# A change to a kernel

A Trainium2 kernel in Tile. Each change is traced through the code before it is run; then its result is given, and at the end why.

## The inputs

From the reference program:

~~~python
kernel_name = 'mk_seq_preln_d1_jaxref_r4_2fe606'
~~~

The reference program's inputs, by name, type and shape:

~~~text
L0_attn_hidden_states: float32 [1, 4096, 1024]
L0_attn_in_proj_w: float32 [1024, 4096]
L0_attn_conv_w: float32 [2048, 4]
L0_attn_conv_b: float32 [2048]
L0_attn_x_proj_w: float32 [96, 2048]
L0_attn_dt_proj_w: float32 [2048, 64]
L0_attn_dt_bias: float32 [2048]
L0_attn_A_log: float32 [2048, 16]
L0_attn_D_param: float32 [2048]
L0_attn_out_proj_w: float32 [1024, 2048]
L0_attn_dt_ln_w: float32 [64]
L0_attn_B_ln_w: float32 [16]
L0_attn_C_ln_w: float32 [16]
L0_ffn_q_scales: float32 [1024, 32]
L0_ffn_q_vals: int32 [1024, 32, 32]
L0_ffn_bias: float32 [1024]
~~~

## The kernel

This version passes the check below.

~~~python
import itertools
import math
from contextlib import ExitStack
from functools import partial
import concourse.bass as bass
import concourse.tile as tile
from concourse import mybir
from concourse.masks import make_identity
from concourse._compat import with_exitstack
F32 = mybir.dt.float32
F32R = mybir.dt.float32r
I32 = mybir.dt.int32
AF = mybir.ActivationFunctionType
ALU = mybir.AluOpType
AX = mybir.AxisListType
PSUM = bass.MemoryType.PSUM
DRAM = bass.MemoryType.DRAM
P = 128
TC = 512
TS = 256
BIG = 1e28
LAG = 32
PREP_N = 2
EPI_N = 0
PRE = 3
X_DELAY = 2
X_DELAY_LAST = 3
R_DELAY = 2
O_LAG = 2
B_AHEAD = 2
E_AHEAD = 1
TABLES = "natural_log_exp_and_others"
CAP = 16.0
MM = 213.0
TP = 107.0
@with_exitstack
def mamba_ffn_kernel(ctx, tc, hs, in_w, conv_w, conv_b, xp_w, dt_w, dt_b, a_log, d_par, out_w,
                     dt_ln, b_ln, c_ln, q_scales, q_vals, f_bias, out):
    nc = tc.nc
    _, L, H = hs.shape
    DIN = conv_w.shape[0]
    N = a_log.shape[1]
    R = dt_w.shape[1]
    E = R + 2 * N
    KT = H // P
    ND = DIN // P
    NG = ND // 4
    NHB = H // P
    NTS = TS // P
    sizes = [TC] * (L // TC)
    osizes = [TC] * (L // TC - 1) + [TS] * 2
    starts = [sum(sizes[:i]) for i in range(len(sizes))]
    ostarts = [sum(osizes[:i]) for i in range(len(osizes))]
    NOC = len(osizes)
    NCH = len(sizes)
    hs = hs[0]
    out = out[0]
    def pool(name, bufs, **kw):
        return ctx.enter_context(tc.tile_pool(name=name, bufs=bufs, **kw))
    cst = pool("cst", 1)
    actp = pool("actp", 23)
    wp = pool("wp", 4)
    rows = pool("rows", 4)
    prep = pool("prep", 2)
    smp = pool("smp", 2)
    cio = pool("cio", 4)
    dtp = pool("dtp", 2)
    up = pool("up", 2)
    hp = pool("hp", 6)
    bcp = pool("bcp", 8)
    tmp = pool("tmp", 4)
    ldp = pool("ldp", 2)
    rp = pool("rp", 2)
    ps_a = pool("ps_a", 2, space=PSUM)
    ps_y = pool("ps_y", 1, space=PSUM)
    ps_d = pool("ps_d", 3, space=PSUM)
    dr = pool("dr", 1, space=DRAM)
    def dense(name):
        return ps_d.tile([P, TC], F32, tag="dense", name=name)
    nc.scalar.preload_act_table_set(TABLES)
    ident = cst.tile([P, P], F32, name="ident")
    make_identity(nc, ident)
    mhalf = cst.tile([P, 16], F32, name="mhalf")
    nc.vector.memset(mhalf, -0.5)
    def dtile(name, shape):
        return dr.tile(shape, F32, name=name)
    wi_s = [[dtile(f"wi{m}_{q}", [P, 2, 4, P]) for q in range(2)] for m in range(2 * ND)]
    wo_s = [[[dtile(f"wo{b}_{h}_{q}", [P, 2, 4, P]) for q in range(2)] for h in range(2)] for b in range(NHB)]
    wf_s = [[dtile(f"wf{b}_{q}", [P, 2, 4, P]) for q in range(2)] for b in range(NHB)]
    xp_s = [dtile(f"xp{g}", [P, 4, E]) for g in range(NG)]
    dtw_s = [dtile(f"dtw{g}", [P, 4, 2, P]) for g in range(NG)]
    xc_s = [[dtile(f"xc{c}_{g}", [P, 4, sizes[c]]) for g in range(NG)] for c in range(NCH)]
    sz_s = [[dtile(f"sz{c}_{g}", [P, 4, sizes[c]]) for g in range(NG)] for c in range(NCH)]
    y_s = [[dtile(f"y{c}_{g}", [P, 4, osizes[c]]) for g in range(NG)] for c in range(NOC)]
    b_s = [dtile(f"b{c}", [2 * N, sizes[c]]) for c in range(NCH)]
    b0_s = [[dtile(f"b0{c}_{s}", [N]) for s in range(sizes[c] // TS)] for c in range(NCH)]
    o_s = [[dtile(f"o{c}_{b}", [P, osizes[c]]) for b in range(NHB)] for c in range(NOC)]
    x1b_s = [dtile(f"x1b{c}", [osizes[c], H]) for c in range(NOC)]
    def split(hi, lo, src):
        with tc.high_priority(1000):
            nc.scalar.copy(hi, src)
            nc.vector.tensor_tensor(lo, src, hi.bitcast(F32), ALU.subtract)
    def prep_xp():
        raw = rows.tile([P, 1024], F32, tag="row", name="xraw")
        for k in range(DIN // 1024):
            if k:
                raw = rows.tile([P, 1024], F32, tag="row", name="xraw")
            nc.sync.dma_start(raw[:E], xp_w[:, k * 1024:(k + 1) * 1024])
            for q in range(2):
                ps = dense("xpps")
                for i in range(4):
                    nc.tensor.transpose(ps[:, i * P:i * P + E], raw[:E, (q * 4 + i) * P:(q * 4 + i + 1) * P],
                                        ident[:E, :E])
                xw = cio.tile([P, TC], F32, tag="cio", name="xw")[:, :4 * E].rearrange("p (a b) -> p a b", b=E)
                nc.scalar.copy(xw, ps.rearrange("p (a b) -> p a b", b=P)[:, :, :E])
                nc.sync.dma_start(xp_s[k * 2 + q], xw)
                yield 4 * TP
    def prep_dtw():
        for q in range(ND // 4):
            raw = cio.tile([P, 4, P], F32, tag="cio", name="dtraw")
            src = dt_w[q * 512:(q + 1) * 512].rearrange("(a p) r -> p a r", p=P)
            nc.sync.dma_start(raw[:, :, 0:R], src)
            nc.sync.dma_start(raw[:, :, R:2 * R], src)
            ps = dense("dtps")
            for i in range(4):
                nc.tensor.transpose(ps[:, i * P:(i + 1) * P], raw[:, i, :], ident)
            hi = cio.tile([P, 4, P], F32R, tag="cio", name="dthi")
            lo = cio.tile([P, 4, P], F32R, tag="cio", name="dtlo")
            split(hi, lo, ps.rearrange("p (a b) -> p a b", b=P))
            nc.sync.dma_start(dtw_s[q][:, :, 0, :], hi.bitcast(F32))
            nc.sync.dma_start(dtw_s[q][:, :, 1, :], lo.bitcast(F32))
            yield 4 * TP
    wcount = [0, False]
    def wtile(name):
        wcount[0] += 1
        if wcount[1] and wcount[0] % 2:
            return hp.tile([P, 2, 4, P], F32R, tag="h", name=name)
        return wp.tile([P, 2, 4, P], F32R, tag="w", name=name)
    def prep_out_w():
        for b in range(NHB):
            for h in range(2):
                raw = rows.tile([P, 1024], F32, tag="row", name="oraw")
                nc.sync.dma_start(raw, out_w[b * P:(b + 1) * P, h * 1024:(h + 1) * 1024])
                for q in range(2):
                    w = wtile("owt")
                    ps = dense("ops")
                    for i in range(4):
                        nc.tensor.transpose(ps[:, i * P:(i + 1) * P], raw[:, (q * 4 + i) * P:(q * 4 + i + 1) * P], ident)
                    split(w[:, 0], w[:, 1], ps.rearrange("p (a b) -> p a b", b=P))
                    nc.sync.dma_start(wo_s[b][h][q], w.bitcast(F32))
                yield 8 * TP
    def prep_ffn_w():
        for b in range(NHB):
            qi = rows.tile([P, 1024], I32, tag="row", name="qi")
            nc.sync.dma_start(qi, q_vals[b * P:(b + 1) * P].rearrange("p a b -> p (a b)"))
            sc = smp.tile([P, 32], F32, tag="sc", name="qs")
            nc.sync.dma_start(sc, q_scales[b * P:(b + 1) * P])
            raw = rows.tile([P, 1024], F32, tag="row", name="wraw")
            nc.vector.tensor_scalar(raw, qi, -128.0, None, ALU.add)
            r3 = raw.rearrange("p (a b) -> p a b", b=32)
            nc.vector.tensor_tensor(r3, r3, sc.unsqueeze(2).to_broadcast([P, 32, 32]), ALU.mult)
            for q in range(2):
                w = wtile("fwt")
                ps = dense("fps")
                for i in range(4):
                    nc.tensor.transpose(ps[:, i * P:(i + 1) * P], raw[:, (q * 4 + i) * P:(q * 4 + i + 1) * P], ident)
                split(w[:, 0], w[:, 1], ps.rearrange("p (a b) -> p a b", b=P))
                nc.sync.dma_start(wf_s[b][q], w.bitcast(F32))
            yield 8 * TP
    def normalize(row):
        st = smp.tile([P, 2, 6], F32, tag="st", name="st")
        for k in range(2):
            nc.vector.bn_stats(st[:, k], row[:, k * 512:(k + 1) * 512])
        mv = smp.tile([P, 2], F32, tag="mv", name="mv")
        nc.vector.bn_aggr(mv, st.rearrange("p a b -> p (a b)"))
        rs = smp.tile([P, 1], F32, tag="rs", name="rs")
        nc.gpsimd.tensor_scalar(rs, mv[:, 1:2], 1e-5, None, ALU.add)
        nc.gpsimd.tensor_tensor(rs, rs, mhalf[:, 0:1], ALU.pow)
        nm = smp.tile([P, 1], F32, tag="nm", name="nm")
        nc.gpsimd.tensor_scalar(nm, mv[:, 0:1], rs, -1.0, ALU.mult, ALU.mult)
        nc.scalar.activation(row, row, AF.Identity, scale=rs, bias=nm)
    def norm_transpose(src_rows):
        rw = []
        nt = src_rows.shape[0] // P
        for tb in range(nt):
            if id(src_rows) in last_x:
                row = last_x[id(src_rows)][:, tb, :]
            else:
                row = rows.tile([P, H], F32, tag="row", name="row")
                nc.sync.dma_start(row, src_rows[tb * P:(tb + 1) * P, :])
            normalize(row)
            rw.append(row)
        act = []
        yield act
        for k in range(KT):
            ps = dense("nps")[:, :nt * P]
            for tb in range(nt):
                nc.tensor.transpose(ps[:, tb * P:(tb + 1) * P], rw[tb][:, k * P:(k + 1) * P], ident)
            a = act_pair("nh", nt * P)
            split(a[0], a[1], ps)
            act.append(a)
            yield nt * TP
    norms = {}
    last_y = {}
    last_x = {}
    writes = {}
    norm_it = {}
    def start(kind, c):
        assert kind == "x" or writes[id(x1b_s[c])] == NHB
        src = hs[starts[c]:starts[c] + sizes[c], :] if kind == "x" else x1b_s[c]
        it = norm_transpose(src)
        norms[kind, c] = (next(it), it)
        side.insert(0, [1, itertools.islice(it, PRE)])
    def finish(kind, c):
        if (kind, c) not in norms:
            if kind == "f" and writes.get(id(x1b_s[c]), 0) < NHB:
                yield from flush()
            start(kind, c)
        act, it = norms.pop((kind, c))
        norm_it[id(act)] = it
        return act
    def act_pair(name, sz):
        t = actp.tile([P, TC], F32R, tag="act", name=name)
        if 2 * sz <= TC:
            return t[:, :sz], t[:, sz:2 * sz]
        return t[:, :sz], actp.tile([P, TC], F32R, tag="act", name=name)[:, :sz]
    def side_step():
        while side:
            v = next(side[0][1], None)
            if v is not None:
                yield v
                return
            side.pop(0)
    def drain():
        while side:
            yield from side_step()
    later = []
    side = []
    def flush():
        while later:
            yield later.pop(0)[1]()
    def product(ps, w, act):
        for k in range(KT):
            if k == 4:
                for e in later:
                    e[0] -= 1
                for e in [e for e in later if e[0] <= 0]:
                    later.remove(e)
                    yield e[1]()
            if k == 2 and side:
                for _ in range(side[0][0]):
                    yield from side_step()
            while len(act) < KT:
                yield next(norm_it[id(act)])
            hi, lo = act[k]
            wk = w[k // 4]
            nc.tensor.matmul(ps, wk[:, 0, k % 4, :], hi, start=(k == 0), stop=False)
            nc.tensor.matmul(ps, wk[:, 0, k % 4, :], lo, start=False, stop=False)
            nc.tensor.matmul(ps, wk[:, 1, k % 4, :], hi, start=False, stop=(k == KT - 1))
            yield 3 * MM * hi.shape[-1] / TC
    def load_w(src):
        w = []
        for q in range(2):
            w.append(wtile("wt"))
            nc.sync.dma_start(w[q].bitcast(F32), src[q])
        return w
    def load_wi(c, m):
        if c > 0:
            return load_w(wi_s[m])
        if m < ND:
            raw = hp.tile([P, KT, P], F32, tag="h", name="wiraw")
        else:
            raw = rows.tile([P, KT, P], F32, tag="row", name="wiraw")
        nc.sync.dma_start(raw, in_w[:, m * P:(m + 1) * P].rearrange("(k p) m -> p k m", p=P))
        w = []
        for q in range(2):
            w.append(wtile("wi"))
            split(w[q][:, 0], w[q][:, 1], raw[:, q * 4:q * 4 + 4, :])
            nc.sync.dma_start(wi_s[m][q], w[q].bitcast(F32))
        return w
    def silu(pre):
        s = nc.scalar.activation(pre, pre, AF.Silu)
        p = nc.scalar.preload_act_table_set(TABLES)
        tc.add_manual_dep(p.ins, s.ins.name, mybir.DependencyInfo(mybir.DependencyClass.NoSync,
                          mybir.DependencyReason.DATA), reason="tables follow silu")
    ctx_c = [dict() for _ in range(NCH)]
    done_marks = set()
    def gen_x(c, mixed, nxt=None):
        t0, sz = starts[c], sizes[c]
        nt = sz // P
        act = yield from finish("x", c)
        ctx_c[c]["xn"] = act
        ssm = smp.tile([P, TC // P, E], F32, tag="ssm", name="ssm", bufs=1)[:, :nt]
        corr = smp.tile([P, ND, 3], F32, tag="corr", name="corr")
        part = smp.tile([P, ND, 3], F32, tag="part", name="part")
        nc.gpsimd.tensor_tensor(corr, halo, cw[:, :, 0:1].to_broadcast([P, ND, 3]), ALU.mult)
        for k in (1, 2):
            q = part[:, :, 0:3 - k]
            nc.gpsimd.tensor_tensor(q, halo[:, :, k:3], cw[:, :, k:k + 1].to_broadcast([P, ND, 3 - k]), ALU.mult)
            nc.gpsimd.tensor_tensor(corr[:, :, 0:3 - k], corr[:, :, 0:3 - k], q, ALU.add)
        nx = 2 if mixed else 4
        for p in range(ND // nx):
            if nxt and p == ND // nx - 1 - (PRE + 3) // 4:
                start(*nxt)
            pre = prep.tile([P, 4, TC], F32, tag="pre", name="pre")[:, :, :sz]
            for i in range(4):
                j = i // 2 if mixed else i
                m = p * nx + j
                if mixed and i % 2:
                    yield from z_tile(c, m, act, pre[:, nx + j, :])
                    continue
                w = load_wi(c, m)
                ps = dense("ips")[:, :sz]
                yield from product(ps, w, act)
                with tc.high_priority(1000):
                    t = pre[:, j, :]
                    nc.scalar.activation(t, ps, AF.Identity, scale=cw[:, m, 3:4], bias=cb[:, m:m + 1])
                    for k in (2, 1, 0):
                        o = t[:, 3 - k:]
                        nc.vector.scalar_tensor_tensor(o, ps[:, 0:sz - 3 + k], cw[:, m, k:k + 1], o, ALU.mult, ALU.add)
                    nc.vector.tensor_copy(halo[:, m, :], ps[:, sz - 3:sz])
            nc.gpsimd.tensor_tensor(pre[:, 0:nx, 0:3], pre[:, 0:nx, 0:3], corr[:, p * nx:(p + 1) * nx, :], ALU.add)
            silu(pre)
            g, h = divmod(p * nx, 4)
            nc.sync.dma_start(xc_s[c][g][:, h:h + nx, :], pre[:, 0:nx, :])
            if mixed:
                nc.sync.dma_start(sz_s[c][g][:, h:h + nx, :], pre[:, nx:, :])
                done_marks.add(("z", c, g, h))
            later.append([X_DELAY if p < ND // nx - 1 else X_DELAY_LAST, partial(x_proj, c, p * nx, nx, pre, ssm)])
        later.append([X_DELAY_LAST, partial(rms_norms, c, ssm)])
    def x_proj(c, m, nx, pre, ssm):
        xw = []
        for j in range(0, nx, 2):
            xw.append(smp.tile([P, 2, E], F32, tag="xw", name="xwl"))
            nc.sync.dma_start(xw[-1], xp_s[m // 4][:, (m + j) % 4:(m + j) % 4 + 2])
        nt = sizes[c] // P
        ps = dense("xps")
        for tb in range(nt):
            for j in range(nx):
                nc.tensor.matmul(ps[:, tb * E:(tb + 1) * E], pre[:, j, tb * P:(tb + 1) * P], xw[j // 2][:, j % 2, :],
                                 start=(j == 0), stop=(j == nx - 1))
        v = ps[:, :nt * E].rearrange("p (a b) -> p a b", b=E)
        with tc.high_priority(1000):
            if m == 0:
                nc.vector.tensor_copy(ssm, v)
            else:
                nc.vector.tensor_tensor(ssm, v, ssm, ALU.add)
        return nx * nt * MM
    def rms_norms(c, ssm):
        sz = sizes[c]
        nt = sz // P
        sq = cio.tile([P, TC], F32, tag="cio", name="sq")[:, :nt * E].rearrange("p (a b) -> p a b", b=E)
        nc.scalar.activation(sq, ssm, AF.Square)
        ms = smp.tile([P, 3, TC // P], F32, tag="ms", name="ms")[:, :, :nt]
        for i, (a, b) in enumerate(((0, R), (R, R + N), (R + N, E))):
            nc.vector.tensor_reduce(ms[:, i, :], sq[:, :, a:b], AX.X, ALU.add)
            nc.vector.tensor_scalar(ms[:, i, :], ms[:, i, :], 1.0 / (b - a), 1e-6, ALU.mult, ALU.add)
        nc.gpsimd.tensor_tensor(ms, ms, mhalf[:, 0:3 * nt].rearrange("p (a b) -> p a b", b=nt), ALU.pow)
        nrm = cio.tile([P, TC], F32, tag="cio", name="nrm")[:, :nt * E].rearrange("p (a b) -> p a b", b=E)
        for i, (a, b) in enumerate(((0, R), (R, R + N), (R + N, E))):
            nc.vector.tensor_tensor(nrm[:, :, a:b], ssm[:, :, a:b],
                                    ms[:, i, :].unsqueeze(2).to_broadcast([P, nt, b - a]), ALU.mult)
        lnb_ = lnw.unsqueeze(1)
        dd = cio.tile([P, TC // P, 2 * R], F32, tag="cio", name="dd")[:, :nt]
        for k in range(2):
            nc.vector.tensor_tensor(dd[:, :, k * R:(k + 1) * R], nrm[:, :, 0:R],
                                    lnb_[:, :, 0:R].to_broadcast([P, nt, R]), ALU.mult)
        bc = smp.tile([P, TC // P, 2 * N], F32, tag="bc", name="bc")[:, :nt]
        nc.vector.tensor_tensor(bc, nrm[:, :, R:E], lnb_[:, :, R:E].to_broadcast([P, nt, 2 * N]), ALU.mult)
        for s in range(sz // TS):
            nc.sync.dma_start(b0_s[c][s].rearrange("(a b) -> a b", a=1), bc[0:1, s * NTS, 0:N])
        later.append([R_DELAY if c else 1, partial(rms_transpose, c, dd, bc)])
        return 0.0
    def rms_transpose(c, dd, bc):
        sz = sizes[c]
        nt = sz // P
        ps = dense("rps")[:, :sz]
        for tb in range(nt):
            nc.tensor.transpose(ps[:, tb * P:(tb + 1) * P], dd[:, tb, :], ident)
        hf = cio.tile([P, TC], F32R, tag="cio", name="hf")[:, :sz]
        rr = rp.tile([P, TC], F32R, tag="rr", name="rr")[:, :sz]
        nc.scalar.copy(rr[0:R], ps[0:R])
        nc.scalar.copy(hf[R:2 * R], ps[R:2 * R])
        nc.vector.tensor_tensor(rr[R:2 * R], ps[R:2 * R], hf[R:2 * R].bitcast(F32), ALU.subtract)
        ctx_c[c]["rr"] = rr
        ps = dense("bps")[:, :sz]
        for tb in range(nt):
            nc.tensor.transpose(ps[0:2 * N, tb * P:(tb + 1) * P], bc[:, tb, :], ident)
        bt = cio.tile([2 * N, TC], F32, tag="cio", name="bt")[:, :sz]
        nc.scalar.copy(bt, ps[0:2 * N])
        nc.sync.dma_start(b_s[c], bt)
        done_marks.add(("x", c))
        return 2 * nt * TP
    def gen_z(c):
        act = ctx_c[c].pop("xn")
        sz = sizes[c]
        for g in range(NG):
            pre = prep.tile([P, 4, TC], F32, tag="pre", name="prez")[:, :, :sz]
            for j in range(4):
                yield from z_tile(c, g * 4 + j, act, pre[:, j, :])
            silu(pre)
            nc.sync.dma_start(sz_s[c][g], pre)
            done_marks.add(("z", c, g, 2))
    def z_tile(c, m, act, dst):
        w = load_wi(c, ND + m)
        ps = dense("zps")[:, :sizes[c]]
        yield from product(ps, w, act)
        with tc.high_priority(1000):
            nc.scalar.copy(dst, ps)
    def gen_out(c, half, nxt=None):
        t0, sz = ostarts[c], osizes[c]
        act = []
        for g in (2 * half, 2 * half + 1):
            for j in range(4):
                if (c, g, j) in last_y:
                    act.append(last_y[c, g, j])
                    continue
                hi, lo = act_pair("yh", sz)
                y = lo.bitcast(F32)
                nc.sync.dma_start(y, y_s[c][g][:, j, :])
                with tc.high_priority(1000):
                    nc.scalar.copy(hi, y)
                    nc.gpsimd.tensor_tensor(lo, y, hi.bitcast(F32), ALU.subtract)
                act.append((hi, lo))
        if half and c == NOC - 1:
            last_x[id(x1b_s[c])] = prep.tile([P, 4, TC], F32, tag="pre", name="x1").rearrange(
                "p a b -> p (a b)").rearrange("p (a b) -> p a b", b=H)
        for b in range(NHB):
            if nxt and b == NHB - 1 - PRE:
                start(*nxt)
            w = load_w(wo_s[b][half])
            ev = cio.tile([P, TC], F32, tag="cio", name="ev")[:, :sz]
            if half:
                nc.sync.dma_start(ev, o_s[c][b])
            ps = dense("ops")[:, :sz]
            yield from product(ps, w, act)
            if half == 0:
                with tc.high_priority(1000):
                    nc.scalar.copy(ev, ps)
                nc.sync.dma_start(o_s[c][b], ev)
            else:
                with tc.high_priority(1000):
                    nc.vector.tensor_tensor(ev, ps, ev, ALU.add)
                back(ev, b, hs[t0:t0 + sz, :], x1b_s[c])
    def back(ev, b, src, dst):
        nt = src.shape[0] // P
        xb = cio.tile([P, TC // P, P], F32, tag="cio", name="xb")[:, :nt]
        nc.sync.dma_start(xb, src[:, b * P:(b + 1) * P].rearrange("(a p) h -> p a h", p=P))
        later.append([1, partial(back2, b, ev, xb, dst)])
    def back2(b, ev, xb, dst):
        with tc.high_priority(1000):
            nt = xb.shape[1]
            pt = dense("bkps")[:, :nt * P]
            for tb in range(nt):
                nc.tensor.transpose(pt[:, tb * P:(tb + 1) * P], ev[:, tb * P:(tb + 1) * P], ident)
            x1 = last_x[id(dst)][:, :, b * P:(b + 1) * P] if id(dst) in last_x else xb
            nc.vector.tensor_tensor(x1, pt.rearrange("p (a b) -> p a b", b=P), xb, ALU.add)
        nc.sync.dma_start(dst[:, b * P:(b + 1) * P].rearrange("(a p) h -> p a h", p=P), x1)
        writes[id(dst)] = writes.get(id(dst), 0) + 1
        return nt * TP
    def gen_ffn(c):
        t0, sz = ostarts[c], osizes[c]
        act = yield from finish("f", c)
        for b in range(NHB):
            w = load_w(wf_s[b])
            ps = dense("fps")[:, :sz]
            yield from product(ps, w, act)
            ev = cio.tile([P, TC], F32, tag="cio", name="ev")[:, :sz]
            with tc.high_priority(1000):
                nc.scalar.activation(ev, ps, AF.Identity, bias=fb[:, b:b + 1])
            back(ev, b, x1b_s[c], out[t0:t0 + sz, :])
    def load_bc(c, s, k):
        t = []
        for i, nm in enumerate(("bb", "cc")):
            x = bcp.tile([P, 2, TS], F32, tag=nm, name=nm)
            src = b_s[c][i * N + 2 * k:i * N + 2 * k + 2, s * TS:(s + 1) * TS]
            nc.sync.dma_start(x, src.partition_broadcast(P))
            t.append(x)
        return t
    fgt = dense
    def prep_group(c, s, g):
        rr = ctx_c[c]["rr"][:, s * TS:(s + 1) * TS]
        xl = ldp.tile([P, 4, TS], F32, tag="xl", name="xl", bufs=1)
        nc.sync.dma_start(xl, xc_s[c][g][:, :, s * TS:(s + 1) * TS])
        dt = dtp.tile([P, 4, TS], F32, tag="dt", name="dt")
        if (c, s, g) == (0, 0, 0):
            w0 = hp.tile([P, 4, 2, P], F32R, tag="h", name="dtw0")
            nc.sync.dma_start(w0.bitcast(F32), dtw_s[g])
        for k in range(2):
            ps = fgt("dps")
            for i in range(2):
                j = 2 * k + i
                o = ps[:, i * TS:(i + 1) * TS]
                if (c, s, g) == (0, 0, 0):
                    w = w0[:, j]
                else:
                    w = ldp.tile([P, 2, P], F32R, tag="dtw", name="dtwt", bufs=2)
                    nc.sync.dma_start(w.bitcast(F32), dtw_s[g][:, j])
                nc.tensor.matmul(o, w[:, 0, :], rr, start=True, stop=False)
                nc.tensor.matmul(o, w[0:R, 1, :], rr[0:R], start=False, stop=True)
            r = tmp.tile([P, TC], F32, tag="tmp", name="r")
            for i in range(2):
                d = g * 4 + 2 * k + i
                o = slice(i * TS, (i + 1) * TS)
                nc.scalar.activation(r[:, o], ps[:, o], AF.Relu, scale=-1.0, bias=capd[:, d:d + 1])
            nc.scalar.activation(r, r, AF.Exp, scale=-1.0, bias=capc)
            l = tmp.tile([P, TC], F32, tag="tmp", name="l")
            nc.scalar.activation(l, r, AF.Ln, bias=lnb)
            q = tmp.tile([P, TC], F32, tag="tmp", name="q")
            nc.scalar.activation(q, r, AF.Square, scale=math.sqrt(0.5))
            nc.gpsimd.tensor_tensor(r, r, q, ALU.subtract)
            for i in range(2):
                d = g * 4 + 2 * k + i
                o = slice(i * TS, (i + 1) * TS)
                nc.vector.scalar_tensor_tensor(ps[:, o], ps[:, o], dtb[:, d:d + 1], l[:, o], ALU.add, ALU.max)
            nc.vector.tensor_tensor(dt[:, 2 * k:2 * k + 2, :], ps.rearrange("p (a b) -> p a b", b=TS),
                                    r.rearrange("p (a b) -> p a b", b=TS), ALU.max)
        u = up.tile([P, 4, TS], F32, tag="u", name="u")
        gs = slice(g * 4, g * 4 + 4)
        cy = smp.tile([P, 4, N], F32, tag="cy", name="cy")
        nc.gpsimd.tensor_tensor(cy, amat[:, gs, :], dt[:, :, 0:1].to_broadcast([P, 4, N]), ALU.mult)
        nc.scalar.activation(cy, cy, AF.Exp)
        b0 = smp.tile([P, N], F32, tag="b0", name="b0")
        nc.sync.dma_start(b0, b0_s[c][s].partition_broadcast(P))
        nc.gpsimd.tensor_tensor(u, dt, xl, ALU.mult)
        nc.gpsimd.memset(dt[:, :, 0:1], BIG)
        ub = smp.tile([P, 4, N], F32, tag="ub", name="ub")
        nc.gpsimd.tensor_tensor(ub, u[:, :, 0:1].to_broadcast([P, 4, N]), b0.unsqueeze(1).to_broadcast([P, 4, N]), ALU.mult)
        nc.gpsimd.tensor_tensor(cy, cy, state[:, gs, :], ALU.mult)
        nc.gpsimd.tensor_tensor(cy, cy, ub, ALU.add)
        return dt, u, cy
    def epilogue(c, s, g, hf, yt):
        ts_ = slice(s * TS, (s + 1) * TS)
        j0 = 2 * hf
        xl = ldp.tile([P, 2, TS], F32, tag="xe", name="xe", bufs=2)
        nc.sync.dma_start(xl, xc_s[c][g][:, j0:j0 + 2, ts_])
        zl = ldp.tile([P, 2, TS], F32, tag="xe", name="ze", bufs=2)
        nc.sync.dma_start(zl, sz_s[c][g][:, j0:j0 + 2, ts_])
        ps = dense("yps")
        for j in range(2):
            for tb in range(NTS):
                nc.tensor.transpose(ps[:, j * TS + tb * P:j * TS + (tb + 1) * P], yt[:, tb, j, :], ident)
        for j in range(2):
            d = g * 4 + j0 + j
            o = ps[:, j * TS:(j + 1) * TS]
            nc.vector.scalar_tensor_tensor(xl[:, j, :], xl[:, j, :], dpar[:, d:d + 1], o, ALU.mult, ALU.add)
        nc.gpsimd.tensor_tensor(xl, xl, zl, ALU.mult)
        t = starts[c] + s * TS
        o = max(i for i in range(NOC) if ostarts[i] <= t)
        ts_ = slice(t - ostarts[o], t - ostarts[o] + TS)
        if (c, s, g) == blocks[-1]:
            for j in range(2):
                hi, lo = act_pair("yh", TS)
                nc.scalar.copy(hi, xl[:, j, :])
                nc.vector.tensor_tensor(lo, xl[:, j, :], hi.bitcast(F32), ALU.subtract)
                last_y[o, g, j0 + j] = hi, lo
        else:
            nc.sync.dma_start(y_s[o][g][:, j0:j0 + 2, ts_], xl)
        if ts_.stop == osizes[o] and hf == 1:
            done_marks.add(("y", o, g))
    def unit_b(v):
        c, s, g, hf, k = v["at"]
        dt, u, cy = v["pre"]
        bb = bts[c, s, k][0]
        h = v["h"] = hp.tile([P, 2, 2, TS], F32, tag="h", name="h")
        js = slice(2 * hf, 2 * hf + 2)
        nc.gpsimd.tensor_tensor(h[:, :, :, 1:], u[:, js, 1:].unsqueeze(1).to_broadcast([P, 2, 2, TS - 1]),
                                bb[:, :, 1:].unsqueeze(2).to_broadcast([P, 2, 2, TS - 1]), ALU.mult)
        nc.scalar.copy(h[:, :, :, 0], cy[:, js, 2 * k:2 * k + 2].rearrange("p j n -> p n j"))
    def unit_e(v):
        c, s, g, hf, k = v["at"]
        dt = v["pre"][0]
        da = v["da"] = ps_a.tile([P, 2, 2, TS], F32, tag="da", name="da")
        for n in range(2):
            for j in range(2):
                d = g * 4 + 2 * hf + j
                nc.scalar.activation(da[:, n, j, :], dt[:, 2 * hf + j, :], AF.Exp, scale=amat[:, d, 2 * k + n:2 * k + n + 1])
    def unit_s(v, py):
        c, s, g, hf, k = v["at"]
        cc = bts[c, s, k][1]
        h, da = v.pop("h"), v.pop("da")
        flat = da.rearrange("p n a b -> p (n a b)")
        hflat = h.rearrange("p n a b -> p (n a b)")
        cb_ = cc.unsqueeze(2).to_broadcast([P, 2, 2, TS])
        if k % 3 == 1:
            nc.vector.tensor_tensor_scan(hflat, flat, hflat, 0.0, ALU.mult, ALU.add)
            last = h[:, :, :, TS - 1]
            hc = hp.tile([P, 2, 2, TS], F32, tag="h", name="hc")
            nc.gpsimd.tensor_tensor(hc, h, cb_, ALU.mult)
        else:
            nc.vector.tensor_tensor_scan(flat, flat, hflat, 0.0, ALU.mult, ALU.add)
            last = da[:, :, :, TS - 1]
            nc.vector.tensor_tensor(h, da, cb_, ALU.mult)
            hc = h
        if not (c == NCH - 1 and s == sizes[c] // TS - 1):
            g0 = g * 4 + 2 * hf
            nc.scalar.copy(state[:, g0:g0 + 2, 2 * k:2 * k + 2].rearrange("p j n -> p n j"), last)
        for n in range(2):
            for tb in range(NTS):
                for j in range(2):
                    i = tb * 2 + j
                    nc.tensor.matmul(py[:, i * P:(i + 1) * P], hc[:, n, j, tb * P:(tb + 1) * P], ident, is_transpose=True,
                                     start=(k == 0 and n == 0 and i == 0), stop=(k == N // 2 - 1 and n == 1), skip_group_check=True)
    def run_all(g):
        for _ in g:
            pass
    def chain(*gens):
        for g in gens:
            yield from g
    start("x", 0)
    capc = cst.tile([P, 1], F32, name="capc")
    nc.vector.memset(capc, CAP)
    lnb = cst.tile([P, 1], F32, name="lnb")
    nc.vector.memset(lnb, 1.0 - 2.0 ** -22)
    cw = cst.tile([P, ND, 4], F32, name="cw")
    nc.sync.dma_start(cw, conv_w.rearrange("(d p) k -> p d k", p=P))
    cb = cst.tile([P, ND], F32, name="cb")
    nc.sync.dma_start(cb, conv_b.rearrange("(d p) -> p d", p=P))
    dtb = cst.tile([P, ND], F32, name="dtb")
    capd = cst.tile([P, ND], F32, name="capd")
    dpar = cst.tile([P, ND], F32, name="dpar")
    fb = cst.tile([P, NHB], F32, name="fb")
    amat = cst.tile([P, ND, N], F32, name="amat")
    lnw = cst.tile([P, E], F32, name="lnw")
    state = cst.tile([P, ND, N], F32, name="state")
    nc.vector.memset(state, 0.0)
    halo = cst.tile([P, ND, 3], F32, name="halo")
    nc.gpsimd.memset(halo, 0.0)
    def load_consts():
        nc.sync.dma_start(dtb, dt_b.rearrange("(d p) -> p d", p=P))
        nc.vector.tensor_scalar(capd, dtb, -1.0, CAP, ALU.mult, ALU.add)
        nc.sync.dma_start(dpar, d_par.rearrange("(d p) -> p d", p=P))
        nc.sync.dma_start(fb, f_bias.rearrange("(d p) -> p d", p=P))
        nc.sync.dma_start(amat, a_log.rearrange("(d p) n -> p d n", p=P))
        nc.scalar.activation(amat, amat, AF.Exp)
        nc.vector.tensor_scalar(amat, amat, -1.0, -1e-25, ALU.mult, ALU.min)
        nc.sync.dma_start(lnw[:, 0:R], dt_ln.partition_broadcast(P))
        nc.sync.dma_start(lnw[:, R:R + N], b_ln.partition_broadcast(P))
        nc.sync.dma_start(lnw[:, R + N:E], c_ln.partition_broadcast(P))
        yield from prep_xp()
    side.append([1, chain(load_consts(), prep_dtw())])
    run_all(gen_x(0, False))
    def gen_outs(o, nxt=None):
        if o == 0:
            yield from drain()
            side.append([1, prep_ffn_w()])
        for h in range(2):
            yield from wait_mark(("y", o, 2 * h + 1))
            yield from gen_out(o, h, nxt if h == 1 else None)
    def gen_all():
        yield from gen_z(0)
        side.append([1, prep_out_w()])
        o = f = 0
        for c in range(1, NCH):
            yield from gen_x(c, True, ("f", f) if f < o else None)
            while f < o:
                yield from drain()
                yield from gen_ffn(f)
                f += 1
            while ostarts[o] + osizes[o] <= starts[c] - O_LAG * TC:
                yield from gen_outs(o, ("x", c + 1) if o > 0 and c + 1 < NCH else None)
                o += 1
        while o < NOC - 1:
            yield from gen_outs(o, ("f", f) if f < o else None)
            o += 1
            yield from drain()
            if f < NOC - 2:
                yield from gen_ffn(f)
                f += 1
        yield from wait_mark(("y", o, 1))
        yield from gen_out(o, 0, ("f", f))
        while f < NOC - 1:
            yield from drain()
            yield from gen_ffn(f)
            f += 1
        yield from wait_mark(("y", o, 3))
        yield from gen_out(o, 1)
        yield from flush()
        yield from gen_ffn(f)
    def wait_mark(m):
        while m not in done_marks:
            yield 1e9
    blocks = [(c, s, g) for c in range(NCH) for s in range(sizes[c] // TS) for g in range(NG)]
    total = 48 * 4 * TP + (L - osizes[-1]) / TC * (24 * (24 * MM) + 16 * 4 * TP + 32 * TP)
    total += (L - sizes[0]) / TC * (16 * 24 * MM + 40 * TP + 64 * MM) + L / TC * 16 * 24 * MM
    total += 24 * 8 * MM
    bg = gen_all()
    done = 0.0
    over = False
    def pull(target=None, until=None):
        nonlocal done, over
        while not over:
            if until is not None:
                if until in done_marks:
                    return
            elif done >= target:
                return
            try:
                v = next(bg)
                if v >= 1e9:
                    assert until is None
                    return
                done += v
            except StopIteration:
                over = True
    pull(until=("x", 0))
    pres = {blocks[0]: prep_group(*blocks[0])}
    bts = {}
    for k in range(N // 2):
        bts[0, 0, k] = load_bc(0, 0, k)
    units = [dict(at=(c, s, g, hf, k)) for c, s, g in blocks for hf in range(2) for k in range(N // 2)]
    def ahead(i, stage):
        if i < len(units):
            units[i]["pre"] = pres[units[i]["at"][:3]]
            stage(units[i])
    for i in range(B_AHEAD):
        ahead(i, unit_b)
    for i in range(E_AHEAD):
        ahead(i, unit_e)
    pend = None
    for i, v in enumerate(units):
        c, s, g, hf, k = v["at"]
        if k == 0:
            py = ps_y.tile([P, TC], F32, tag="py", name="py")
        ahead(i + B_AHEAD, unit_b)
        ahead(i + E_AHEAD, unit_e)
        unit_s(v, py)
        v.clear()
        if k == EPI_N and pend is not None:
            pull(until=("z", pend[0], pend[2], 2))
            with tc.high_priority(1000):
                epilogue(*pend)
            pend = None
        pull(total * max(0, i + 1 - LAG) / (len(units) - LAG))
        b = blocks.index((c, s, g)) + 1
        if b < len(blocks):
            if hf == 0 and k == PREP_N:
                if blocks[b][1:] == (0, 0):
                    pull(until=("x", c + 1))
                with tc.high_priority(1000):
                    pres[blocks[b]] = prep_group(*blocks[b])
            if g == NG - 1 and hf == 1:
                c2, s2, _ = blocks[b]
                bts[c2, s2, k] = load_bc(c2, s2, k)
        if k == N // 2 - 1:
            with tc.high_priority(1000):
                yt = tmp.tile([P, NTS, 2, P], F32, tag="tmp", name="yt")
                nc.scalar.copy(yt.rearrange("p a b c -> p (a b c)"), py)
            pend = (c, s, g, hf, yt)
    pull(1e30)
    with tc.high_priority(1000):
        epilogue(*pend)
    wcount[1] = True
    while not over:
        pull(1e30)
    run_all(flush())
_INS = ['L0_attn_hidden_states', 'L0_attn_in_proj_w', 'L0_attn_conv_w', 'L0_attn_conv_b', 'L0_attn_x_proj_w',
        'L0_attn_dt_proj_w', 'L0_attn_dt_bias', 'L0_attn_A_log', 'L0_attn_D_param', 'L0_attn_out_proj_w',
        'L0_attn_dt_ln_w', 'L0_attn_B_ln_w', 'L0_attn_C_ln_w', 'L0_ffn_q_scales', 'L0_ffn_q_vals', 'L0_ffn_bias']
def kernel(**inputs):
    import numpy as _np
    import concourse.bacc as _bacc
    import concourse.tile as _tile
    from concourse import mybir as _mybir
    from concourse.bass_utils import run_bass_kernel_spmd as _run
    nc = _bacc.Bacc("TRN2", target_bir_lowering=False, num_devices=1)
    arrays, args = {}, []
    for name in _INS:
        a = _np.ascontiguousarray(inputs[name])
        arrays[f"in_{name}_dram"] = a
        args.append(nc.dram_tensor(f"in_{name}_dram", a.shape, _mybir.dt.from_np(a.dtype), kind="ExternalInput").ap())
    shape = inputs[_INS[0]].shape
    args.append(nc.dram_tensor("out_0_dram", shape, _mybir.dt.float32, kind="ExternalOutput").ap())
    with _tile.TileContext(nc, schedule_with_timeline_sim=True) as tc:
        mamba_ffn_kernel(tc, *args)
    r = _run(nc, [arrays], core_ids=[0])
    return r.results[0]["out_0_dram"]
~~~

## The check

Each version is built for the chip and then run in the instruction-level simulator with its race detector on. The run must end, and the outputs must be finite and agree with the reference within bounds. A version can fail by a data race, a semaphore race, a deadlock, NaN or inf, wrong values, a read of memory that it has not written, or a refusal by the build. The simulator fills memory that was never written with NaN and refuses most reads of bytes that still belong to an earlier tile. Tile gives a tile its slot at its first write; tiles of one tag take their slots in the order in which the code first writes them, while other ready work may be reordered; a deadlock over slots is found when the kernel is built.

## Change 1, to the kernel above

~~~diff
--- before.py
+++ after.py
@@ -27,7 +27,7 @@
 X_DELAY_LAST = 3
 R_DELAY = 2
 O_LAG = 2
-B_AHEAD = 2
+B_AHEAD = 3
 E_AHEAD = 1
 TABLES = "natural_log_exp_and_others"
 CAP = 16.0
@@ -66,7 +66,7 @@
     cio = pool("cio", 4)
     dtp = pool("dtp", 2)
     up = pool("up", 2)
-    hp = pool("hp", 6)
+    hp = pool("hp", 7)
     bcp = pool("bcp", 8)
     tmp = pool("tmp", 4)
     ldp = pool("ldp", 2)
~~~

### Trace

1. The diff, hunk by hunk.
   - `B_AHEAD = 2` becomes 3. `unit_b` for unit i+3 is now issued before `unit_s` of unit i, so one more `h` tile of tag "h" is live. It indexes `pres` and `bts` one unit earlier.
   - `pool("hp", 6)` becomes 7. Tag "h" gets one more SBUF slot. No PSUM pool, semaphore or shape changes.

2. Are `pres` entries present one unit earlier? From `raw = rows.tile([P, 1024]...)`, the q loop of two groups of four 128-blocks and the two 512 halves in `normalize`, H = 1024. `out_w` is read in two 1024 halves, so DIN = 2048, ND = 16 and NG = 4. `dt_w` fills `raw[:, :, 0:R]` and `R:2 * R` of a P-wide tile that is transposed whole, so R = 64. With `bcp` at 8 slots and `load_bc` called for `range(N // 2)` before any use, N = 16 and E = 96 fit. A block then has 16 units. `prep_group` of the next block runs at hf 0, k 2, which is unit 2 of the block. The first lookup of the next block comes from unit 13 (13+3 = 16). Unit 2 precedes unit 13, so the key exists.

3. Are `bts` entries present? At g = 3, hf = 1, `bts[c2, s2, k]` is written in iteration k, after its `ahead` calls. Iteration k = 5 (unit 13) asks for index 0, loaded at k = 0. Iteration k = 7 asks for index 2, loaded at k = 2. First trip: the prologue builds units 0, 1, 2 with indices 0 to 2, all loaded by the loop before it. Last trip: `if i < len(units)` stops the excess calls. No missing key.

4. Can "h" slots starve? At unit i the live tiles are h of i, i+1, i+2 and i+3. At `k % 3 == 1` there is also `hc`, making five, and an earlier `hc` may still be read by its transposes. `hc` is written after h of i+3, and its slot comes from an earlier unit whose readers were all issued before. Seven slots cover this. The `w0` and `wiraw` tiles come before the unit loop, and `wtile` only takes "h" slots once `wcount[1] = True`, after it. No cycle is seen.

5. Does `unit_b` run too early for its data? It reads `u` and `cy` of `v["pre"]`; the next block's `u`, `cy` are second slots of bufs=2 pools, and the third block's `prep_group` comes at unit 2 of the next block, when the old block's units are done. The `cy` copies and `state` copies are tracked tile accesses. Values are unchanged.

6. Does the seventh slot fit? An "h" tile is 2·2·256·4 = 4096 bytes per partition, as is a `[P, 2, 4, P]` one. The total is near the limit, so it is added in bytes, small tiles rounded up to 32.
   - cst: 512+64+32+32+256+64·4+32+1024+384+1024+192 = 3808.
   - actp: 23·2048 = 47104.
   - wp 16384, rows 16384, prep 2·8192 = 16384.
   - smp: sc 256, st 128, mv/rs/nm 192, ssm 1536, corr and part 768, xw 1536, ms 128, bc 1024, cy 512, b0 128, ub 512, total 6720.
   - cio 8192, dtp 8192, up 8192.
   - bcp: two tags, 8·2048 each, 32768.
   - tmp 8192; ldp: xl 4096, xe 4096, dtw 2048, total 10240; rp 4096.
   - Everything but hp: 186656.

7. With hp at 6·4096 = 24576 the sum is 211232. With 7·4096 = 28672 it is 215328. The Trainium skill's SBUF page gives 224 KiB active per partition less 16 KiB of descriptor scratch, about 208 KiB, which is 212992 bytes. The old kernel leaves 1760 bytes; the new one exceeds the limit by 2336. Rounding does not decide this: without it the small tiles shrink by only a couple of hundred bytes, far less than 2336.

8. Could some pool's space be shared? Every pool is opened by `ctx.enter_context` and lives to the end of the kernel, and `ssm`, `xl`, `xe`, `dtw` are already counted at their own `bufs`. Nothing is freed early, so all pools coexist.

9. Weighing: the deeper look-ahead itself is sound in keys, slots and values. The added 4 KiB does not fit, and this is met at pool allocation on every schedule, before anything runs. The forecast is a refusal by the build for lack of SBUF. The remaining doubt is whether the scratch reserve is exactly 16 KiB.

Verdict before the run: the build refuses it (chance of passing: 6 in 100).

### Result

The version was refused by the build.

~~~text
ValueError: Not enough space for pool "rp" with 4 kb per partition, max_allocated=0 in MemoryType.SB. There was 1.5625 kb per partition left
  Pool allocated at kernel.py:59
  line 775, in kernel: mamba_ffn_kernel(tc, *args)
~~~

## Trying a fix

Step 7 found this: pool "rp", opened last in SBUF, needs 4 kb and finds 1.5625 kb, a shortage of 2496 bytes. A repair must free that; one 4096-byte "w" slot suffices, since code order keeps at most three "w" tiles live, and both changed lines stay.

~~~diff
--- before.py
+++ after.py
@@ -60,5 +60,5 @@
     cst = pool("cst", 1)
     actp = pool("actp", 23)
-    wp = pool("wp", 4)
+    wp = pool("wp", 3)
     rows = pool("rows", 4)
     prep = pool("prep", 2)
~~~

The smaller "wp" leaves 5696 bytes for the 4096 of "rp", so 1600 remain. The new risk is starvation of tag "w": a product holds two weight tiles, and a side step inside it holds one "owt" or "fwt", whose split and store are issued before the next is written. Three slots cover that without a cycle. PSUM is untouched, and the deeper look-ahead passed the trace; a hidden race or slot cycle remains a small risk. Chance of passing: 88 in 100.

The patched version passed the check.

The run confirms that one 4096-byte slot frees enough SBUF and that three "w" slots give no deadlock at the build and no race in the simulator; the patched version was not run on a chip. Step 7 found only that the space runs out: the name of the pool and the 1.5625 kb come from the build's message. The patch cures the shortage and keeps both changed lines. It gives up one slot for loading the next product's weights early. Another place, untried, is `tmp` at 3 with `dtw` at `bufs=1`, which frees 3072 bytes.

## Why change 1 failed

All SBUF pools stay open together through `ctx.enter_context`, so their sizes add up, and the pool refused is the first one that no longer fits, which need not be the one that grew. The limit is the roughly 208 KiB per partition that the Trainium skill's page "SBUF — State Buffer" gives. Before the change, six "h" slots left 5696 bytes for `rp`, and 1600 after it.

On a chip. The build refuses this version, so no program exists and nothing reaches a chip.

The trace in hindsight. The deciding steps were 6 and 7, which added the pools in bytes and set the total against the limit.

Step 7 has two wrong numbers. "The old kernel leaves 1760 bytes": by the message it leaves 1600. "Exceeds the limit by 2336": the shortfall is 4096 − 1600 = 2496. The 160-byte difference lies outside the tiles summed in step 6, whose entries recount correctly to 186656 without `hp`.

The doubt in step 9 about the 16 KiB reserve did not change the outcome. The patched version keeps `B_AHEAD = 3` and seven "h" slots and passes, which agrees with steps 2 to 5 as far as the check goes.

To carry over. When a change adds a slot to a pool in a kernel whose SBUF is nearly full, multiply out each tag's slots in bytes per partition and compare the total with the limit, since the pool refused may be a later one that the change did not touch.
